# Start-up and tail rescheduling of the fused ConvNeXt block and gate kernel: early statistics for image 0, image 1 prepared inside the first up-projections, borrowed buffers, and work split between ScalarE and VectorE

A Trainium2 kernel in Tile, reviewed for correctness before it was run.

## The reference

~~~python
import numpy as np
import jax
import jax.numpy as jnp
def _softmax(x, axis=-1):
    return jax.nn.softmax(x, axis=axis)
def _gelu(x):
    return jax.nn.gelu(x, approximate=True)
def _silu(x):
    return jax.nn.silu(x)
def _sigmoid(x):
    return jax.nn.sigmoid(x)
def _layernorm(x, axis=-1, eps=1e-5):
    m = jnp.mean(x, axis=axis, keepdims=True)
    v = jnp.var(x, axis=axis, keepdims=True)
    return (x - m) / jnp.sqrt(v + eps)
def _scatter_add(tgt, idx, src, axis=0):
    return tgt.at[idx].add(src)
def _segment_sum(src, seg, n):
    return jax.ops.segment_sum(src, seg, n)
kernel_name = 'mk_conv_seq_d2_conv_nchw384_93e2cc'
def setup_inputs(seed: int = 0):
    np.random.seed(seed)
    _w = jnp.asarray
    def _rec_inputs():
        import jax
        import jax.numpy as jnp
        _gk = jax.random.key(seed)
        x = 7.572e-06 + 1 * jax.random.normal(jax.random.fold_in(_gk, 1), (32, 384, 28, 28), jnp.float32)
        return x
    x = _rec_inputs()
    def _L0_conv_setup():
        import jax, jax.numpy as jnp
        import numpy as np
        C = 384
        H = 4 * C
        EPS_LN = 1e-06
        EPS_GRN = 1e-06
        key = jax.random.key(seed)
        ks = jax.random.split(key, 8)
        x = jax.random.normal(ks[0], (32, C, 28, 28), dtype=jnp.float32)
        dw_w = jax.random.normal(ks[1], (C, 1, 7, 7), dtype=jnp.float32) * 0.02
        dw_b = jnp.zeros((C,), dtype=jnp.float32)
        ln_g = jnp.ones((C,), dtype=jnp.float32)
        ln_b = jnp.zeros((C,), dtype=jnp.float32)
        w1 = jax.random.normal(ks[2], (C, H), dtype=jnp.float32) * 0.02
        b1 = jnp.zeros((H,), dtype=jnp.float32)
        grn_g = jnp.zeros((H,), dtype=jnp.float32)
        grn_b = jnp.zeros((H,), dtype=jnp.float32)
        w2 = jax.random.normal(ks[3], (H, C), dtype=jnp.float32) * 0.02
        b2 = jnp.zeros((C,), dtype=jnp.float32)
        return {'x': x, 'dw_w': dw_w, 'dw_b': dw_b, 'ln_g': ln_g, 'ln_b': ln_b, 'w1': w1, 'b1': b1, 'grn_g': grn_g, 'grn_b': grn_b, 'w2': w2, 'b2': b2}
    _L0_conv_all = _L0_conv_setup()
    _L0_conv_in = {k: v for k, v in _L0_conv_all.items() if k in ('dw_w', 'dw_b', 'ln_g', 'ln_b', 'w1', 'b1', 'grn_g', 'grn_b', 'w2', 'b2', )}
    del _L0_conv_all
    def _L1_conv_setup():
        import jax, jax.numpy as jnp
        import numpy as np
        B, C, H, W_SP = (32, 384, 64, 64)
        R = 8
        STD = 0.02
        key = jax.random.key(seed)
        ks = jax.random.split(key, 6)
        return {'x': jax.random.normal(ks[0], (B, C, H, W_SP), dtype=jnp.float32), 'W1': jax.random.normal(ks[1], (R, C), dtype=jnp.float32) * STD, 'W2_1': jax.random.normal(ks[2], (R, C // R), dtype=jnp.float32) * STD, 'W2_2': jax.random.normal(ks[3], (R,), dtype=jnp.float32) * STD, 'W3': jax.random.normal(ks[4], (R, C), dtype=jnp.float32) * STD, 'Wfc': jax.random.normal(ks[5], (C, 3 * R), dtype=jnp.float32) * STD}
    _L1_conv_all = _L1_conv_setup()
    _L1_conv_in = {k: v for k, v in _L1_conv_all.items() if k in ('W1', 'W2_1', 'W2_2', 'W3', 'Wfc', )}
    del _L1_conv_all
    return {
        "x": x,
        "L0_conv_dw_w": _L0_conv_in["dw_w"],
        "L0_conv_dw_b": _L0_conv_in["dw_b"],
        "L0_conv_ln_g": _L0_conv_in["ln_g"],
        "L0_conv_ln_b": _L0_conv_in["ln_b"],
        "L0_conv_w1": _L0_conv_in["w1"],
        "L0_conv_b1": _L0_conv_in["b1"],
        "L0_conv_grn_g": _L0_conv_in["grn_g"],
        "L0_conv_grn_b": _L0_conv_in["grn_b"],
        "L0_conv_w2": _L0_conv_in["w2"],
        "L0_conv_b2": _L0_conv_in["b2"],
        "L1_conv_W1": _L1_conv_in["W1"],
        "L1_conv_W2_1": _L1_conv_in["W2_1"],
        "L1_conv_W2_2": _L1_conv_in["W2_2"],
        "L1_conv_W3": _L1_conv_in["W3"],
        "L1_conv_Wfc": _L1_conv_in["Wfc"],
    }
def reference(x, L0_conv_dw_w, L0_conv_dw_b, L0_conv_ln_g, L0_conv_ln_b, L0_conv_w1, L0_conv_b1, L0_conv_grn_g, L0_conv_grn_b, L0_conv_w2, L0_conv_b2, L1_conv_W1, L1_conv_W2_1, L1_conv_W2_2, L1_conv_W3, L1_conv_Wfc):
    import jax
    import jax.numpy as jnp
    def _L0_conv_ref(x, dw_w, dw_b, ln_g, ln_b, w1, b1, grn_g, grn_b, w2, b2):
        import jax, jax.numpy as jnp
        import numpy as np
        C = 384
        H = 4 * C
        EPS_LN = 1e-06
        EPS_GRN = 1e-06
        residual = x
        y = jax.lax.conv_general_dilated(x, dw_w, window_strides=(1, 1), padding=[(3, 3), (3, 3)], dimension_numbers=('NCHW', 'OIHW', 'NCHW'), feature_group_count=C)
        y = y + dw_b[None, :, None, None]
        y = jnp.transpose(y, (0, 2, 3, 1))
        mu = jnp.mean(y, axis=-1, keepdims=True)
        var = jnp.mean(jnp.square(y - mu), axis=-1, keepdims=True)
        y = (y - mu) * jax.lax.rsqrt(var + EPS_LN) * ln_g + ln_b
        y = jnp.einsum('bhwc,cf->bhwf', y, w1) + b1
        y = jax.nn.gelu(y, approximate=False)
        gx = jnp.sqrt(jnp.sum(jnp.square(y), axis=(1, 2), keepdims=True))
        nx = gx / (jnp.mean(gx, axis=-1, keepdims=True) + EPS_GRN)
        y = grn_g * (y * nx) + grn_b + y
        y = jnp.einsum('bhwf,fc->bhwc', y, w2) + b2
        y = jnp.transpose(y, (0, 3, 1, 2))
        return residual + y
    def _L1_conv_ref(x, W1, W2_1, W2_2, W3, Wfc):
        import jax, jax.numpy as jnp
        import numpy as np
        B, C, H, W_SP = (32, 384, 64, 64)
        R = 8
        STD = 0.02
        b, c, h, w = x.shape
        r = W1.shape[0]
        avg = jnp.mean(x, axis=(2, 3))
        mx = jnp.max(x, axis=(2, 3))
        mn = jnp.min(x, axis=(2, 3))
        avg_out = avg @ W1.T
        max_out = jnp.einsum('brg,rg->br', mx.reshape(b, r, c // r), W2_1) * W2_2
        min_out = mn @ W3.T
        combined = jnp.concatenate([avg_out, max_out, min_out], axis=1)
        logits = combined @ Wfc.T
        return jax.nn.sigmoid(logits[:, :, None, None] + x)
    def _gn(v, G=32, eps=1e-5):
        B_, C_, H_, W_ = v.shape
        g = v.reshape(B_, G, C_ // G, H_, W_)
        m = jnp.mean(g, axis=(2, 3, 4), keepdims=True)
        s = jnp.var(g, axis=(2, 3, 4), keepdims=True)
        return ((g - m) / jnp.sqrt(s + eps)).reshape(v.shape)
    def _ln_c(v, eps=1e-6):
        m = jnp.mean(v, axis=1, keepdims=True)
        s = jnp.var(v, axis=1, keepdims=True)
        return (v - m) / jnp.sqrt(s + eps)
    def _ln_t(v, eps=1e-5):
        m = jnp.mean(v, axis=-1, keepdims=True)
        s = jnp.var(v, axis=-1, keepdims=True)
        return (v - m) / jnp.sqrt(s + eps)
    def _to_tokens(v):
        B_, C_, H_, W_ = v.shape
        return v.reshape(B_, C_, H_ * W_).transpose(0, 2, 1)
    def _from_tokens(t, like):
        B_, C_, H_, W_ = like.shape
        return t.transpose(0, 2, 1).reshape(B_, C_, H_, W_)
    x = _L0_conv_ref(x, L0_conv_dw_w, L0_conv_dw_b, L0_conv_ln_g, L0_conv_ln_b, L0_conv_w1, L0_conv_b1, L0_conv_grn_g, L0_conv_grn_b, L0_conv_w2, L0_conv_b2)
    x = _L1_conv_ref(x, L1_conv_W1, L1_conv_W2_1, L1_conv_W2_2, L1_conv_W3, L1_conv_Wfc)
    return x
~~~

## The kernel before

This version passed the check below.

~~~python
from contextlib import ExitStack
import concourse.bass as bass
import concourse.tile as tile
from concourse import mybir
from concourse.masks import make_identity
from concourse._compat import with_exitstack
F32 = mybir.dt.float32
AF = mybir.ActivationFunctionType
ALU = mybir.AluOpType
AX = mybir.AxisListType
P = 128
C = 384
CB = C // P
FF = 4 * C
FB = FF // P
HW = 28
NT = HW * HW
NH = NT // 2
RH = HW // 2
R = 8
EPS = 1e-6
RW = 4
NJ = HW // RW
PW = P // RW
XC = 32
TC = 8
YC = 16
NB = P // XC
REACH = 3 * PW
MW = P + 2 * REACH
FL = MW + P
NLAST = XC // YC
FORMS = (
    ("p", None, "2b", "1b", ALU.subtract),
    ("q", None, "1a", "1b", ALU.add),
    ("w", "1b", "0b", "1b", ALU.add),
    ("r", None, "q", "2b", ALU.subtract),
    ("s", None, "r", "2a", ALU.subtract),
    ("t", None, "0b", "q", ALU.add),
    ("u", None, "t", "0a", ALU.add),
    ("v", None, "u", "2a", ALU.subtract),
    ("x", "0a", "v", "w", ALU.subtract),
    ("z", "0b", "v", "2b", ALU.subtract),
)
EARLY = 7
SLOTS = 6
STEPS = (
    ("0b", "+10-11", "G", 1, "-0b+1b"),
    ("0a", "+00", "D", 1, "-1a+0a"),
    ("p", "-20+21", "B", 1, "-2b"),
    ("s", "-02", "E", 1, "+0a"),
    ("r", "+02-20+21", "B", 0, "+2a"),
    ("2a", "-02+20+22", "E", 0, "+2a"),
    ("1a", "+01+20-21", "B", 0, "+0a"),
    ("t", "+00+10-11", "C", 1, "+0b"),
    ("x", "+20", "A", 1, "+2a"),
    ("u", "-00-10-12", "C", 0, "-1a"),
    ("v", "-12-20", "A", 0, "+1a"),
    ("w", "-11+20", "F", 1, "+1a-1b"),
    ("z", "+12", "A", 0, "-1b"),
    ("q", "+00-01-02+10-11", "B", 0, "-0b"),
    ("2b", "+12+20-21-22", "A", 0, "-2b"),
)
NS = len(STEPS)
UPSTEPS = (
    ("x", "+20", "A", 1, (("A", "copy", "2a"),)),
    ("p", "+20-21", "B", 1, (("B", "copy", "2b"),)),
    ("s", "-02", "C", 1, (("C", "copy", "0a"),)),
    ("v", "-12-20", "A", 0, (("A", "sub", "2b"),)),
    ("r", "-02+20-21", "B", 0, (("B", "sub", "2a"),)),
    ("2a", "-02+20+22", "C", 0, (("C", "add", "2a"),)),
    ("w", "-11+20", "A", 0, (("A", "copy", "E"),)),
    ("1a", "-01-20+21", "B", 0, (("B", "rsub", "E"),)),
    ("z", "-12", "D", 1, (("D", "add", "2b"),)),
    ("0b", "-10+11", "A", 0, (("A", "copy", "1b"), ("D", "rsub", "1b"))),
    ("0a", "-00", "B", 0, (("B", "sub", "0a"),)),
    ("t", "+00+10-11", "H", 1, (("H", "add", "E"),)),
    ("q", "-00+01+02-10+11", "A", 0, (("A", "plus", "0b"),)),
    ("u", "+00+10+12", "B", 0, (("B", "minus", "1a"),)),
    ("2b", "-12-20+21+22", "F", 1, (("F", "add", "2b"),)),
)
KT = FB // 3
def terms(text):
    return [
        (1 if text[i] == "+" else -1, int(text[i + 1]), text[i + 2])
        for i in range(0, len(text), 3)
    ]
@with_exitstack
def convnext_gate_kernel(
    ctx: ExitStack,
    tc: tile.TileContext,
    x: bass.AP,
    dw_w: bass.AP,
    cvec: bass.AP,
    w1: bass.AP,
    fvec: bass.AP,
    w2: bass.AP,
    aw: bass.AP,
    w22: bass.AP,
    wfcT: bass.AP,
    out: bass.AP,
):
    nc = tc.nc
    B = x.shape[0]
    N = NJ * B
    const = ctx.enter_context(tc.tile_pool(name="const", bufs=1))
    dram = ctx.enter_context(tc.tile_pool(name="dram", bufs=1, space=bass.MemoryType.DRAM))
    smp = ctx.enter_context(tc.tile_pool(name="smp", bufs=3))
    pss = ctx.enter_context(tc.tile_pool(name="pss", bufs=1, space=bass.MemoryType.PSUM))
    def small(name):
        return pss.tile([P, 512], F32, tag="small", name=name)
    fs = [dram.tile([P, FL], F32, name=f"fs_{cb}") for cb in range(CB)]
    NY = C // YC
    yd = dram.tile([P, NY - NLAST, B, NJ * YC], F32, name="yd")
    u1d = dram.tile([KT, P, NS, P], F32, name="u1d")
    u2d = dram.tile([NS, P, KT * P], F32, name="u2d")
    yl = dram.tile([P, NLAST, B, NJ * YC], F32, name="yl")
    dww = const.tile([P, CB, 49], F32, name="dww")
    nc.sync.dma_start(dww, dw_w.rearrange("(cb p) t -> p cb t", p=P))
    ident = const.tile([P, P], F32, name="ident")
    make_identity(nc, ident)
    cv = const.tile([P, 5, CB], F32, name="cv")
    nc.sync.dma_start(cv, cvec.rearrange("v (cb p) -> p v cb", p=P))
    _, lng_t, lnb_t, b2_t, w21_t = (cv[:, i, :] for i in range(5))
    fv = const.tile([P, 3, FB], F32, name="fv")
    b1_t, gg_t, gb_t = (fv[:, i, :] for i in range(3))
    ones_f = const.tile([P, P], F32, name="ones_f")
    nc.gpsimd.memset(ones_f, 1.0 / FF)
    eps_t = const.tile([P, 1], F32, name="eps_t")
    nc.gpsimd.memset(eps_t, EPS)
    yip = ctx.enter_context(tc.tile_pool(name="yip", bufs=1))
    yis = {}
    with ExitStack() as one:
        tp = one.enter_context(tc.tile_pool(name="tp", bufs=1))
        xip = one.enter_context(tc.tile_pool(name="xip", bufs=4))
        xtp = one.enter_context(tc.tile_pool(name="xtp", bufs=2))
        ufp = one.enter_context(tc.tile_pool(name="ufp", bufs=2))
        ycp = one.enter_context(tc.tile_pool(name="ycp", bufs=2))
        psx = one.enter_context(tc.tile_pool(name="psx", bufs=3, space=bass.MemoryType.PSUM))
        psc = one.enter_context(tc.tile_pool(name="psc", bufs=4, space=bass.MemoryType.PSUM))
        dwb = tp.tile([P, C], F32, name="dwb")
        nc.sync.dma_start(dwb, cvec[0:1, :].broadcast_to([P, C]))
        w1s = tp.tile([P, CB, FF], F32, name="w1s")
        w2s = tp.tile([P, FB, C], F32, name="w2s")
        tab = tp.tile([P, CB, FL], F32, name="tab")
        nc.vector.memset(tab, 0.0)
        t0 = REACH + P - 1 - 3 * PW - 3
        for cb in range(CB):
            nc.vector.tensor_copy(
                tab[:, cb, t0 : t0 + 7 * PW].rearrange("p (y x) -> p y x", x=PW)[:, :, :7],
                dww[:, cb, :].rearrange("p (y x) -> p y x", x=7),
            )
            nc.sync.dma_start(fs[cb], tab[:, cb, :])
        NT2 = 3
        T0 = P - REACH
        tmat = [tp.tile([P, TC, T0 + MW], F32, name=f"tmat_{i}") for i in range(NT2)]
        for t in tmat:
            nc.gpsimd.memset(t[:, :, :T0], 0.0)
        NK = C // TC
        def load_t(s):
            base = fs[s * TC // P]
            c0 = s * TC % P
            nc.sync.dma_start(
                tmat[s % NT2][:, :, T0:],
                bass.AP(
                    tensor=base.tensor,
                    offset=base.offset + c0 * FL,
                    ap=[[1, P], [FL, TC], [1, MW]],
                ),
            )
        NPAD = 2
        xpad = [tp.tile([P, HW, PW], F32, name=f"xpad_{i}") for i in range(NPAD)]
        for t in xpad:
            nc.gpsimd.memset(t[:, :, HW:], 0.0)
        NX = C // XC
        NG = B // NB
        GT = NX * NG
        xis = {}
        def load_x(i):
            k, g = divmod(i, NG)
            t = xis[i] = xip.tile([P, NT], F32, tag="xi", name=f"xi_{i}")
            base = x[g * NB, k * XC : k * XC + 1, :]
            nc.sync.dma_start(
                t,
                bass.AP(
                    tensor=base.tensor,
                    offset=base.offset,
                    ap=[[NT, XC], [C * NT, NB], [1, NT]],
                ),
            )
        def pad_x(i):
            nc.gpsimd.tensor_copy(
                xpad[i % NPAD][:, :, :HW], xis.pop(i).rearrange("p (r w) -> p r w", w=HW)
            )
        def turn_x(i, h, xt):
            g = i % NG
            xv = xt.rearrange("p c (j b) -> p j c b", j=NJ)
            j0, j1 = 4 * h, min(NJ, 4 * h + 4)
            pt = psx.tile([P, 4, P], F32, tag="pt", name=f"pt_{i}_{h}")
            for j in range(j0, j1):
                nc.tensor.transpose(
                    pt[:, j - j0, :],
                    xpad[i % NPAD][:, j * RW : (j + 1) * RW, :].rearrange("p r w -> p (r w)"),
                    ident,
                )
            nc.vector.tensor_copy(
                xv[:, j0:j1, :, g * NB : (g + 1) * NB],
                pt[:, : j1 - j0, :].rearrange("p j (c q) -> p j c q", q=NB),
            )
        def new_xt(k):
            return xtp.tile([P, XC, N], F32, tag="xt", name=f"xt_{k}")
        w1v = w1s.rearrange("p k (t m c) -> p t k m c", m=3, c=P)
        w2v = w2s.rearrange("p (t k) (m c) -> p t k m c", k=3, m=CB)
        def form_w(name, wv, text, dst):
            t = ufp.tile([P, KT, P], F32, tag="uf", name=name)
            for n, (sg, m, k) in enumerate(terms(text)):
                blk = wv[:, :, int(k), m, :]
                if n == 0:
                    nc.gpsimd.tensor_scalar(t, blk, float(sg), None, ALU.mult)
                else:
                    nc.gpsimd.tensor_tensor(t, t, blk, ALU.add if sg > 0 else ALU.subtract)
            nc.sync.dma_start(dst, t)
        for s in range(2):
            load_t(s)
        for i in range(4):
            load_x(i)
        nc.sync.dma_start(w1s, w1.rearrange("(cb p) f -> p cb f", p=P))
        xt = new_xt(0)
        for i in range(NG):
            pad_x(i)
            if i + 4 < GT:
                load_x(i + 4)
            for h in range(2):
                turn_x(i, h, xt)
        nc.sync.dma_start(w2s, w2.rearrange("(fb p) c -> p fb c", p=P))
        nc.sync.dma_start(fv, fvec.rearrange("v (fb p) -> p v fb", p=P))
        SK = XC // TC
        GS = NG // SK
        for s in range(NK):
            k, si = divmod(s, SK)
            if s + 2 < NK:
                load_t(s + 2)
            if si == 0:
                xn = new_xt(k + 1) if k + 1 < NX else None
            if s % 2 == 0:
                kt = s // 2
                yc = ycp.tile([P, B, NJ, YC], F32, tag="yc", name=f"yc_{kt}")
            t = tmat[s % NT2]
            for c2 in range(TC // 2):
                pc = psc.tile([P, 2, 256], F32, tag="pc", name=f"pc_{s}_{c2}")
                for ci in range(2):
                    c = 2 * c2 + ci
                    xc = xt[:, si * TC + c, :]
                    nc.tensor.matmul(pc[:, ci, :N], t[:, c, P : 2 * P], xc, start=True, stop=False)
                    nc.tensor.matmul(
                        pc[:REACH, ci, : N - B], t[:, c, 2 * P :], xc[:, B:], start=False, stop=False
                    )
                    nc.tensor.matmul(
                        pc[:, ci, B:N], t[:, c, :P], xc[:, : N - B], start=False, stop=True
                    )
                cc = s * TC + 2 * c2
                cy = cc % YC
                if c2 % 2:
                    nc.vector.tensor_tensor(
                        yc[:, :, :, cy : cy + 2].rearrange("p b j c -> p c j b"),
                        pc[:, :, :N].rearrange("p c (j b) -> p c j b", j=NJ),
                        dwb[:, cc : cc + 2].unsqueeze(2).unsqueeze(3).to_broadcast([P, 2, NJ, B]),
                        ALU.add,
                    )
                else:
                    for ci in range(2):
                        nc.scalar.activation(
                            yc[:, :, :, cy + ci].rearrange("p b j -> p j b"),
                            pc[:, ci, :N].rearrange("p (j b) -> p j b", j=NJ),
                            AF.Identity,
                            bias=dwb[:, cc + ci : cc + ci + 1],
                            scale=1.0,
                        )
                if xn is not None:
                    g, h = divmod(si * (TC // 2) + c2, 2)
                    i = (k + 1) * NG + g
                    if h == 0:
                        pad_x(i)
                        if i + 4 < GT:
                            load_x(i + 4)
                    turn_x(i, h, xn)
            if s % 2:
                yv = yc.rearrange("p b j c -> p b (j c)")
                if kt < NY - NLAST:
                    nc.sync.dma_start(yd[:, kt], yv)
                else:
                    nc.sync.dma_start(yl[:, kt - (NY - NLAST)], yv)
                    nc.vector.tensor_copy(yis[0][:, kt], yc[:, 0])
                if kt == NY - NLAST - 1:
                    yi = yis[0] = yip.tile([P, NY, NJ, YC], F32, tag="yi", name="yi_0")
                    nc.sync.dma_start(
                        yi[:, : NY - NLAST].rearrange("p k j c -> p k (j c)"), yd[:, :, 0, :]
                    )
            if si == SK - 1:
                xt = xn
            i = s // 2 - 2
            if 0 <= i < NS:
                if s % 2 == 0:
                    form_w(f"u1_{i}", w1v, UPSTEPS[i][1], u1d[:, :, i, :].rearrange("t p c -> p t c"))
                else:
                    form_w(
                        f"u2_{i}", w2v, STEPS[i][1], u2d[i].rearrange("p (t c) -> p t c", c=P)
                    )
    xp = ctx.enter_context(tc.tile_pool(name="xp", bufs=2))
    ynp = ctx.enter_context(tc.tile_pool(name="ynp", bufs=3))
    accp = ctx.enter_context(tc.tile_pool(name="accp", bufs=1))
    yp = ctx.enter_context(tc.tile_pool(name="yp", bufs=2))
    dp = ctx.enter_context(tc.tile_pool(name="dp", bufs=SLOTS))
    up1 = ctx.enter_context(tc.tile_pool(name="up1", bufs=2))
    up2 = ctx.enter_context(tc.tile_pool(name="up2", bufs=6))
    tep = ctx.enter_context(tc.tile_pool(name="tep", bufs=2))
    junkp = ctx.enter_context(tc.tile_pool(name="junkp", bufs=1))
    psz = ctx.enter_context(tc.tile_pool(name="psz", bufs=7, space=bass.MemoryType.PSUM))
    def bank(name):
        return psz.tile([P, 512], F32, tag="pz", name=name)
    gate = const.tile([P, 3, CB, 3 * R], F32, name="gate")
    nc.vector.memset(gate, 0.0)
    awt = const.tile([P, 2, CB, R], F32, name="awt")
    nc.sync.dma_start(awt, aw.rearrange("v (cb p) r -> p v cb r", p=P))
    nc.vector.tensor_scalar(gate[:, 0, :, 0:R], awt[:, 0], 1.0 / NT, None, ALU.mult)
    nc.vector.tensor_copy(gate[:, 2, :, 2 * R : 3 * R], awt[:, 1])
    w22b = const.tile([P, R], F32, name="w22b")
    nc.sync.dma_start(w22b, w22.broadcast_to([P, R]))
    grp = const.tile([P, CB, R], F32, name="grp")
    for cb in range(CB):
        nc.vector.tensor_scalar(grp[:, cb, :], w22b, w21_t[:, cb : cb + 1], None, ALU.mult)
    G = C // R
    grp_a = const.tile([P, CB, R], F32, name="grp_a")
    nc.gpsimd.affine_select(
        out=grp_a, in_=grp, pattern=[[P, CB], [-G, R]], compare_op=ALU.is_ge,
        fill=0.0, base=0, channel_multiplier=1,
    )
    grp_b = const.tile([P, CB, R], F32, name="grp_b")
    nc.gpsimd.affine_select(
        out=grp_b, in_=grp_a, pattern=[[-P, CB], [G, R]], compare_op=ALU.is_ge,
        fill=0.0, base=G - 1, channel_multiplier=-1,
    )
    nc.vector.tensor_copy(gate[:, 1, :, R : 2 * R], grp_b)
    wfc = const.tile([3 * R, C], F32, name="wfc")
    nc.sync.dma_start(wfc, wfcT)
    x_tiles, yts, sts, accs, pts, feats = {}, {}, {}, {}, {}, {}
    ssqs, gscs, gates, ys, ops = {}, {}, {}, {}, {}
    def load_x(b):
        xt = x_tiles[b] = xp.tile([P, CB, NT], F32, tag="x", name=f"x_{b}")
        nc.sync.dma_start(xt, x[b].rearrange("(cb p) n -> p cb n", p=P))
    def load_y(b):
        yi = yis[b] = yip.tile([P, NY, NJ, YC], F32, tag="yi", name=f"yi_{b}")
        yk = yi.rearrange("p k j c -> p k (j c)")
        nc.sync.dma_start(yk[:, : NY - NLAST], yd[:, :, b, :])
        nc.sync.dma_start(yk[:, NY - NLAST :], yl[:, :, b, :])
    def stats(b):
        bs = smp.tile([P, NJ, 6], F32, tag="bs", name=f"bs_{b}")
        mv = sts[b] = smp.tile([P, NJ, 2], F32, tag="mv", name=f"mv_{b}")
        for j in range(NJ):
            nc.vector.bn_stats(bs[:, j, :], yis[b][:, :, j, :])
        for j in range(NJ):
            nc.vector.bn_aggr(mv[:, j, :], bs[:, j, :])
    def std(b):
        mv = sts[b]
        sd = smp.tile([P, NJ], F32, tag="sd", name=f"sd_{b}")
        nc.scalar.activation(sd, mv[:, :, 1], AF.Sqrt, bias=eps_t, scale=1.0)
        rstd = smp.tile([P, NJ], F32, tag="rstd", name=f"rstd_{b}")
        nc.vector.reciprocal(rstd, sd)
        nmr = smp.tile([P, NJ], F32, tag="nmr", name=f"nmr_{b}")
        nc.vector.scalar_tensor_tensor(nmr, mv[:, :, 0], -1.0, rstd, ALU.mult, ALU.mult)
        sts[b] = rstd, nmr
    def turn(b, j):
        rstd, nmr = sts[b]
        h = j // 4
        if j == 0:
            accs[b] = accp.tile([P, CB, NT], F32, tag="acc", name=f"acc_{b}")
        if j % 4 == 0:
            pts[b] = [bank(f"py_{b}_{h}_{cb}") for cb in range(CB)]
        yn = ynp.tile([P, C], F32, tag="yn", name=f"yn_{b}_{j}")
        nc.scalar.activation(
            yn.rearrange("p (k c) -> p k c", c=YC), yis[b][:, :, j, :],
            AF.Identity, bias=nmr[:, j : j + 1], scale=rstd[:, j : j + 1],
        )
        for cb in range(CB):
            nc.tensor.transpose(
                pts[b][cb][:, j % 4 * P : (j % 4 + 1) * P], yn[:, cb * P : (cb + 1) * P], ident
            )
        if j % 4 < 3 and j < NJ - 1:
            return
        for cb in range(CB):
            nc.scalar.activation(
                accs[b][:, cb, h * 4 * RW * HW : (j + 1) * RW * HW].rearrange(
                    "p (r w) -> p r w", w=HW
                ),
                pts[b][cb][:, : (j % 4 + 1) * P]
                .rearrange("p (j q) -> p j q", q=P)[:, :, ::-1]
                .rearrange("p j (r w) -> p j r w", w=PW)[:, :, :, :HW],
                AF.Identity,
                bias=lnb_t[:, cb : cb + 1],
                scale=lng_t[:, cb : cb + 1],
            )
    def forms_up(b):
        acc = accs.pop(b)
        o = feats[b] = {
            f"{k}{'ab'[h]}": acc[:, k, h * NH : (h + 1) * NH] for k in range(CB) for h in range(2)
        }
        af = accp.tile([P, len(FORMS) - 1, NH], F32, tag="af", name=f"af_{b}")
        n = 0
        for name, place, in0, in1, op in FORMS:
            if name == "w":
                d = o[place]
            else:
                d = af[:, n, :]
                n += 1
            nc.gpsimd.tensor_tensor(d, o[in0], o[in1], op)
            o[name] = d
    def run(hooks, key):
        for fn in hooks.get(key, ()):
            fn()
    def gelu(b, f):
        y = ys[b][:, f, :]
        nc.scalar.activation(y, y, AF.Gelu, bias=b1_t[:, f : f + 1], scale=1.0)
    def square(b, f):
        if f == 0:
            ssqs[b] = smp.tile([P, FB], F32, tag="ssq", name=f"ssq_{b}")
        junk = junkp.tile([P, NT], F32, tag="junk", name=f"junk_{b}_{f}")
        nc.scalar.activation(junk, ys[b][:, f, :], AF.Square, accum_out=ssqs[b][:, f : f + 1])
    def up(b):
        o = feats.pop(b)
        ym = ys[b] = yp.tile([P, FB, NT], F32, tag="y", name=f"y_{b}")
        for t in range(KT):
            wt = up1.tile([P, NS, P], F32, tag="u1", name=f"u1_{b}_{t}")
            nc.sync.dma_start(wt, u1d[t])
            banks = {}
            z = {
                f"{m}{'ab'[h]}": ym[:, 3 * t + m, h * NH : (h + 1) * NH]
                for m in range(3)
                for h in range(2)
            }
            z["E"] = tep.tile([P, NH], F32, tag="te", name=f"te_{b}_{t}")
            for i, (opnd, _, bk, first, acts) in enumerate(UPSTEPS):
                if first:
                    banks[bk] = bank(f"ph_{b}_{t}_{bk}")
                nc.tensor.matmul(
                    banks[bk][:, :NH], wt[:, i, :], o[opnd],
                    start=(first == 1), stop=True, skip_group_check=True,
                )
                for src, how, to in acts:
                    p, d = banks[src][:, :NH], z[to]
                    if how == "copy":
                        nc.scalar.activation(d, p, AF.Identity)
                    elif how == "add":
                        nc.vector.tensor_tensor(d, d, p, ALU.add)
                    elif how == "sub":
                        nc.vector.tensor_tensor(d, d, p, ALU.subtract)
                    elif how == "rsub":
                        nc.vector.tensor_tensor(d, p, d, ALU.subtract)
                    elif how == "plus":
                        nc.vector.tensor_tensor(d, p, z["E"], ALU.add)
                    else:
                        nc.vector.tensor_tensor(d, p, z["E"], ALU.subtract)
                if i in (3, 7, 11):
                    m = (i - 3) // 4
                    if t >= 1:
                        gelu(b, 3 * (t - 1) + m)
                    if t >= 2:
                        square(b, 3 * (t - 2) + m)
    def grn(b):
        ssq = ssqs.pop(b)
        gx = smp.tile([P, FB], F32, tag="gx", name=f"gx_{b}")
        nc.scalar.activation(gx, ssq, AF.Sqrt)
        gs = smp.tile([P, 1], F32, tag="gs", name=f"gs_{b}")
        nc.vector.tensor_reduce(gs, gx, AX.X, ALU.add)
        pg = small(f"pg_{b}")
        nc.tensor.matmul(pg[:, 0:1], ones_f, gs, start=True, stop=True)
        ge = smp.tile([P, 1], F32, tag="ge", name=f"ge_{b}")
        nc.vector.tensor_scalar(ge, pg[:, 0:1], EPS, None, ALU.add)
        gr = smp.tile([P, 1], F32, tag="gr", name=f"gr_{b}")
        nc.vector.reciprocal(gr, ge)
        gn = smp.tile([P, FB], F32, tag="gn", name=f"gn_{b}")
        nc.vector.scalar_tensor_tensor(gn, gx, gr, gg_t, ALU.mult, ALU.mult)
        gsc = gscs[b] = smp.tile([P, FB], F32, tag="gsc", name=f"gsc_{b}")
        nc.vector.tensor_scalar(gsc, gn, 1.0, None, ALU.add)
    def scale(b, f):
        y = ys[b][:, f, :]
        nc.scalar.activation(
            y, y, AF.Identity, bias=gb_t[:, f : f + 1], scale=gscs[b][:, f : f + 1]
        )
    def forms(b, n0, n1):
        yv = ys[b].rearrange("p (t k) n -> p t k n", k=3)
        if n0 == 0:
            o = ops[b] = {}
            for k in range(3):
                for h in range(2):
                    o[f"{k}{'ab'[h]}"] = yv[:, :, k, h * NH : (h + 1) * NH]
        o = ops[b]
        for name, place, in0, in1, op in FORMS[n0:n1]:
            if place is None:
                d = dp.tile([P, KT, NH], F32, tag="d", name=f"d_{name}_{b}")
            else:
                d = o[place]
            nc.gpsimd.tensor_tensor(d, o[in0], o[in1], op)
            o[name] = d
    def down(b, hooks):
        xt = x_tiles.pop(b)
        o = ops[b]
        st = smp.tile([P, 2, CB], F32, tag="st", name=f"st_{b}")
        sh = smp.tile([P, CB, 2], F32, tag="sh", name=f"sh_{b}")
        left = {}
        for step in STEPS:
            for _, m, h in terms(step[4]):
                left[m, h] = left.get((m, h), 0) + 1
        made = EARLY
        banks = {}
        for i, (opnd, _, bk, first, reads) in enumerate(STEPS):
            while opnd not in o:
                forms(b, made, made + 1)
                made += 1
            wt = up2.tile([P, KT, P], F32, tag="u2", name=f"u2_{b}_{i}")
            nc.sync.dma_start(wt.rearrange("p t c -> p (t c)"), u2d[i])
            if first:
                banks[bk] = bank(f"pz_{b}_{bk}")
            pz = banks[bk]
            for t in range(KT):
                nc.tensor.matmul(
                    pz[:, :NH],
                    wt[:, t, :],
                    o[opnd][:, t, :],
                    start=(first == 1 and t == 0),
                    stop=(t == KT - 1),
                    skip_group_check=True,
                )
            for sg, m, hn in terms(reads):
                h = "ab".index(hn)
                xh = xt[:, m, h * NH : (h + 1) * NH]
                op = ALU.add if sg > 0 else ALU.subtract
                left[m, hn] -= 1
                if left[m, hn]:
                    nc.vector.tensor_tensor(xh, xh, pz[:, :NH], op)
                    continue
                nc.vector.scalar_tensor_tensor(
                    xh, xh, b2_t[:, m : m + 1], pz[:, :NH], ALU.add, op,
                    accum_out=sh[:, m, h : h + 1],
                )
                if not left[m, "ab"[1 - h]]:
                    nc.vector.tensor_reduce(st[:, 0, m : m + 1], xt[:, m, :], AX.X, ALU.max)
                    nc.vector.tensor_reduce(st[:, 1, m : m + 1], xt[:, m, :], AX.X, ALU.min)
            run(hooks, i)
        ys.pop(b)
        ops.pop(b)
        gates[b] = xt, st, sh
    def gate_store(b):
        xt, st, sh = gates.pop(b)
        pa = small(f"pa_{b}")
        cols = [(0, cb, sh[:, cb, h : h + 1]) for cb in range(CB) for h in range(2)]
        cols += [(v, cb, st[:, v - 1, cb : cb + 1]) for v in (1, 2) for cb in range(CB)]
        for n, (v, cb, col) in enumerate(cols):
            nc.tensor.matmul(
                pa[: 3 * R, 0:1], gate[:, v, cb, :], col,
                start=(n == 0), stop=(n == len(cols) - 1),
            )
        comb = smp.tile([3 * R, 1], F32, tag="comb", name=f"comb_{b}")
        nc.vector.tensor_copy(comb, pa[: 3 * R, 0:1])
        pl = small(f"pl_{b}")
        for cb in range(CB):
            nc.tensor.matmul(
                pl[:, cb : cb + 1], wfc[:, cb * P : (cb + 1) * P], comb, start=True, stop=True
            )
        lg = smp.tile([P, CB], F32, tag="lg", name=f"lg_{b}")
        nc.vector.tensor_copy(lg, pl[:, :CB])
        for cb in range(CB):
            nc.scalar.activation(
                xt[:, cb, :], xt[:, cb, :], AF.Sigmoid, bias=lg[:, cb : cb + 1], scale=1.0
            )
        nc.scalar.dma_start(out[b].rearrange("(cb p) n -> p cb n", p=P), xt)
    def beside(b):
        hooks = {}
        def at(step, fn, *args):
            hooks.setdefault(step, []).append(lambda: fn(*args))
        n = b + 1
        if n < B:
            for m in range(3):
                at(0, gelu, n, FB - 3 + m)
        if b + 2 < B:
            for j in range(NJ):
                at((0, 0, 1, 1, 2, 2, 3)[j], turn, b + 2, j)
            at(3, forms_up, b + 2)
        if b + 3 < B:
            at(3, load_y, b + 3)
        if n < B:
            for i in range(6):
                at(4 + i // 2, square, n, FB - 6 + i)
        if b + 3 < B:
            at(8, stats, b + 3)
            at(8, std, b + 3)
        if n < B:
            at(8, grn, n)
        if b >= 1:
            at(9, gate_store, b - 1)
        if b >= 1 and n < B:
            at(9, load_x, n)
        if n < B:
            for f in range(FB):
                at(10 + f // 3, scale, n, f)
            at(NS - 1, forms, n, 0, EARLY)
        return hooks
    stats(0)
    std(0)
    for j in range(NJ):
        turn(0, j)
    forms_up(0)
    if B > 1:
        load_y(1)
        stats(1)
    up(0)
    for b in range(min(2, B)):
        load_x(b)
    for f in range(FB - 3, FB):
        gelu(0, f)
    if B > 1:
        std(1)
        for j in range(NJ):
            turn(1, j)
        forms_up(1)
    for f in range(FB - 6, FB):
        square(0, f)
    grn(0)
    for f in range(FB):
        scale(0, f)
    forms(0, 0, EARLY)
    if B > 2:
        load_y(2)
        stats(2)
        std(2)
    for b in range(B):
        if b + 1 < B:
            up(b + 1)
        down(b, beside(b))
    gate_store(B - 1)
def kernel(**inputs):
    import numpy as np
    import concourse.bacc as bacc
    from concourse.bass_utils import run_bass_kernel_spmd
    def arr(name):
        return np.asarray(inputs[name])
    x = arr("x")
    B = x.shape[0]
    L0, L1 = "L0_conv_", "L1_conv_"
    arrays = {
        "x": x.reshape(B, C, NT),
        "dw_w": arr(L0 + "dw_w").reshape(C, 49),
        "cvec": np.stack(
            [arr(L0 + n) for n in ("dw_b", "ln_g", "ln_b", "b2")] + [arr(L1 + "W2_1").reshape(C)]
        ),
        "w1": arr(L0 + "w1"),
        "fvec": np.stack([arr(L0 + n) for n in ("b1", "grn_g", "grn_b")]),
        "w2": arr(L0 + "w2"),
        "aw": np.stack([arr(L1 + "W1").T, arr(L1 + "W3").T]),
        "w22": arr(L1 + "W2_2").reshape(1, R),
        "wfcT": arr(L1 + "Wfc").T,
    }
    arrays = {f"in_{k}": np.ascontiguousarray(v) for k, v in arrays.items()}
    nc = bacc.Bacc("TRN2", target_bir_lowering=False, num_devices=1)
    args = [
        nc.dram_tensor(k, v.shape, mybir.dt.from_np(v.dtype), kind="ExternalInput").ap()
        for k, v in arrays.items()
    ]
    args.append(nc.dram_tensor("out_0", (B, C, NT), F32, kind="ExternalOutput").ap())
    with tile.TileContext(nc) as tc:
        convnext_gate_kernel(tc, *args)
    r = run_bass_kernel_spmd(nc, [arrays], core_ids=[0])
    return r.results[0]["out_0"].reshape(B, C, HW, HW)
~~~

## The change

The change shortens the serial stretches at both ends of the kernel. Image 0's layer-norm statistics are gathered while the convolution finishes. Image 1's normalisation and transforms run inside `up(0)`, and image 0's GELU, GRN, scaling and forms run inside `up(1)`, with VectorE sharing the affine work. Image 1's features borrow slots from the `x` and `d` tags, and the last image's first forms borrow the idle `acc` and `af` buffers, so its preparation can start earlier. The final store is issued per channel block.

~~~diff
--- before.py
+++ after.py
@@ -244,8 +244,11 @@
                 xn = new_xt(k + 1) if k + 1 < NX else None
             if s % 2 == 0:
                 kt = s // 2
                 yc = ycp.tile([P, B, NJ, YC], F32, tag="yc", name=f"yc_{kt}")
+            if s == NK - 2:
+                warm = smp.tile([P, 1], F32, tag="warm", name="warm", bufs=1)
+                nc.scalar.activation(warm, eps_t, AF.Sqrt)
             t = tmat[s % NT2]
             for c2 in range(TC // 2):
                 pc = psc.tile([P, 2, 256], F32, tag="pc", name=f"pc_{s}_{c2}")
                 for ci in range(2):
@@ -288,15 +291,21 @@
                 yv = yc.rearrange("p b j c -> p b (j c)")
                 if kt < NY - NLAST:
                     nc.sync.dma_start(yd[:, kt], yv)
                 else:
-                    nc.sync.dma_start(yl[:, kt - (NY - NLAST)], yv)
+                    i = kt - (NY - NLAST)
+                    for j in range(NJ):
+                        nc.vector.bn_stats(bs0[:, j, 1 + i, :], yc[:, 0, j, :])
                     nc.vector.tensor_copy(yis[0][:, kt], yc[:, 0])
+                    nc.sync.dma_start(yl[:, i], yv)
                 if kt == NY - NLAST - 1:
                     yi = yis[0] = yip.tile([P, NY, NJ, YC], F32, tag="yi", name="yi_0")
                     nc.sync.dma_start(
                         yi[:, : NY - NLAST].rearrange("p k j c -> p k (j c)"), yd[:, :, 0, :]
                     )
+                    bs0 = smp.tile([P, NJ, 1 + NLAST, 6], F32, tag="bs0", name="bs0", bufs=1)
+                    for j in range(NJ):
+                        nc.vector.bn_stats(bs0[:, j, 0, :], yi[:, : NY - NLAST, j, :])
             if si == SK - 1:
                 xt = xn
             i = s // 2 - 2
             if 0 <= i < NS:
@@ -353,12 +362,15 @@
         yk = yi.rearrange("p k j c -> p k (j c)")
         nc.sync.dma_start(yk[:, : NY - NLAST], yd[:, :, b, :])
         nc.sync.dma_start(yk[:, NY - NLAST :], yl[:, :, b, :])
     def stats(b):
-        bs = smp.tile([P, NJ, 6], F32, tag="bs", name=f"bs_{b}")
         mv = sts[b] = smp.tile([P, NJ, 2], F32, tag="mv", name=f"mv_{b}")
-        for j in range(NJ):
-            nc.vector.bn_stats(bs[:, j, :], yis[b][:, :, j, :])
+        if b == 0:
+            bs = bs0.rearrange("p j i v -> p j (i v)")
+        else:
+            bs = smp.tile([P, NJ, 6], F32, tag="bs", name=f"bs_{b}")
+            for j in range(NJ):
+                nc.vector.bn_stats(bs[:, j, :], yis[b][:, :, j, :])
         for j in range(NJ):
             nc.vector.bn_aggr(mv[:, j, :], bs[:, j, :])
     def std(b):
         mv = sts[b]
@@ -368,52 +380,66 @@
         nc.vector.reciprocal(rstd, sd)
         nmr = smp.tile([P, NJ], F32, tag="nmr", name=f"nmr_{b}")
         nc.vector.scalar_tensor_tensor(nmr, mv[:, :, 0], -1.0, rstd, ALU.mult, ALU.mult)
         sts[b] = rstd, nmr
-    def turn(b, j):
+    def affine(eng, out, in_, mul, add):
+        if eng is nc.vector:
+            eng.tensor_scalar(out, in_, mul, add, ALU.mult, ALU.add)
+        else:
+            eng.activation(out, in_, AF.Identity, bias=add, scale=mul)
+    def turn(b, j, norm=nc.scalar, evac=(nc.scalar,) * CB):
         rstd, nmr = sts[b]
         h = j // 4
         if j == 0:
-            accs[b] = accp.tile([P, CB, NT], F32, tag="acc", name=f"acc_{b}")
+            pool, tag = (xp, "x") if b == 1 else (accp, "acc")
+            accs[b] = pool.tile([P, CB, NT], F32, tag=tag, name=f"acc_{b}")
         if j % 4 == 0:
             pts[b] = [bank(f"py_{b}_{h}_{cb}") for cb in range(CB)]
         yn = ynp.tile([P, C], F32, tag="yn", name=f"yn_{b}_{j}")
-        nc.scalar.activation(
-            yn.rearrange("p (k c) -> p k c", c=YC), yis[b][:, :, j, :],
-            AF.Identity, bias=nmr[:, j : j + 1], scale=rstd[:, j : j + 1],
+        affine(
+            norm, yn.rearrange("p (k c) -> p k c", c=YC), yis[b][:, :, j, :],
+            rstd[:, j : j + 1], nmr[:, j : j + 1],
         )
         for cb in range(CB):
             nc.tensor.transpose(
                 pts[b][cb][:, j % 4 * P : (j % 4 + 1) * P], yn[:, cb * P : (cb + 1) * P], ident
             )
         if j % 4 < 3 and j < NJ - 1:
             return
         for cb in range(CB):
-            nc.scalar.activation(
+            affine(
+                evac[cb],
                 accs[b][:, cb, h * 4 * RW * HW : (j + 1) * RW * HW].rearrange(
                     "p (r w) -> p r w", w=HW
                 ),
                 pts[b][cb][:, : (j % 4 + 1) * P]
                 .rearrange("p (j q) -> p j q", q=P)[:, :, ::-1]
                 .rearrange("p j (r w) -> p j r w", w=PW)[:, :, :, :HW],
-                AF.Identity,
-                bias=lnb_t[:, cb : cb + 1],
-                scale=lng_t[:, cb : cb + 1],
-            )
-    def forms_up(b):
+                lng_t[:, cb : cb + 1],
+                lnb_t[:, cb : cb + 1],
+            )
+    def forms_up(b, eng=nc.gpsimd):
         acc = accs.pop(b)
         o = feats[b] = {
             f"{k}{'ab'[h]}": acc[:, k, h * NH : (h + 1) * NH] for k in range(CB) for h in range(2)
         }
-        af = accp.tile([P, len(FORMS) - 1, NH], F32, tag="af", name=f"af_{b}")
+        ns = len(FORMS) - 1
+        if b == 1:
+            aft = [
+                dp.tile([P, KT, NH], F32, tag="d", name=f"af_{b}_{i}") for i in range(-(-ns // KT))
+            ]
+            af = [aft[n // KT][:, n % KT, :] for n in range(ns)]
+        else:
+            aft = accp.tile([P, ns, NH], F32, tag="af", name=f"af_{b}")
+            af = [aft[:, n, :] for n in range(ns)]
         n = 0
         for name, place, in0, in1, op in FORMS:
             if name == "w":
                 d = o[place]
             else:
-                d = af[:, n, :]
+                d = af[n]
                 n += 1
-            nc.gpsimd.tensor_tensor(d, o[in0], o[in1], op)
+            eng.tensor_tensor(d, o[in0], o[in1], op)
             o[name] = d
     def run(hooks, key):
         for fn in hooks.get(key, ()):
             fn()
@@ -424,9 +450,9 @@
         if f == 0:
             ssqs[b] = smp.tile([P, FB], F32, tag="ssq", name=f"ssq_{b}")
         junk = junkp.tile([P, NT], F32, tag="junk", name=f"junk_{b}_{f}")
         nc.scalar.activation(junk, ys[b][:, f, :], AF.Square, accum_out=ssqs[b][:, f : f + 1])
-    def up(b):
+    def up(b, hooks, squares=True):
         o = feats.pop(b)
         ym = ys[b] = yp.tile([P, FB, NT], F32, tag="y", name=f"y_{b}")
         for t in range(KT):
             wt = up1.tile([P, NS, P], F32, tag="u1", name=f"u1_{b}_{t}")
@@ -462,10 +488,11 @@
                 if i in (3, 7, 11):
                     m = (i - 3) // 4
                     if t >= 1:
                         gelu(b, 3 * (t - 1) + m)
-                    if t >= 2:
+                    if t >= 2 and squares:
                         square(b, 3 * (t - 2) + m)
+                run(hooks, (t, i))
     def grn(b):
         ssq = ssqs.pop(b)
         gx = smp.tile([P, FB], F32, tag="gx", name=f"gx_{b}")
         nc.scalar.activation(gx, ssq, AF.Sqrt)
@@ -480,13 +507,11 @@
         gn = smp.tile([P, FB], F32, tag="gn", name=f"gn_{b}")
         nc.vector.scalar_tensor_tensor(gn, gx, gr, gg_t, ALU.mult, ALU.mult)
         gsc = gscs[b] = smp.tile([P, FB], F32, tag="gsc", name=f"gsc_{b}")
         nc.vector.tensor_scalar(gsc, gn, 1.0, None, ALU.add)
-    def scale(b, f):
+    def scale(b, f, eng=nc.scalar):
         y = ys[b][:, f, :]
-        nc.scalar.activation(
-            y, y, AF.Identity, bias=gb_t[:, f : f + 1], scale=gscs[b][:, f : f + 1]
-        )
+        affine(eng, y, y, gscs[b][:, f : f + 1], gb_t[:, f : f + 1])
     def forms(b, n0, n1):
         yv = ys[b].rearrange("p (t k) n -> p t k n", k=3)
         if n0 == 0:
             o = ops[b] = {}
@@ -494,9 +519,18 @@
                 for h in range(2):
                     o[f"{k}{'ab'[h]}"] = yv[:, :, k, h * NH : (h + 1) * NH]
         o = ops[b]
         for name, place, in0, in1, op in FORMS[n0:n1]:
-            if place is None:
+            if place is None and b == B - 1 and name in "pqr":
+                if name == "p":
+                    spare = accp.tile([P, len(FORMS) - 1, NH], F32, tag="af", name="spare")
+                    o["room"] = spare
+                elif name == "r":
+                    spare = accp.tile([P, 2 * CB, NH], F32, tag="acc", name="spare_r")
+                else:
+                    spare = o["room"][:, KT:]
+                d = spare[:, :KT, :]
+            elif place is None:
                 d = dp.tile([P, KT, NH], F32, tag="d", name=f"d_{name}_{b}")
             else:
                 d = o[place]
             nc.gpsimd.tensor_tensor(d, o[in0], o[in1], op)
@@ -550,8 +584,9 @@
         ops.pop(b)
         gates[b] = xt, st, sh
     def gate_store(b):
         xt, st, sh = gates.pop(b)
+        ov = out[b].rearrange("(cb p) n -> p cb n", p=P)
         pa = small(f"pa_{b}")
         cols = [(0, cb, sh[:, cb, h : h + 1]) for cb in range(CB) for h in range(2)]
         cols += [(v, cb, st[:, v - 1, cb : cb + 1]) for v in (1, 2) for cb in range(CB)]
         for n, (v, cb, col) in enumerate(cols):
@@ -571,14 +606,18 @@
         for cb in range(CB):
             nc.scalar.activation(
                 xt[:, cb, :], xt[:, cb, :], AF.Sigmoid, bias=lg[:, cb : cb + 1], scale=1.0
             )
-        nc.scalar.dma_start(out[b].rearrange("(cb p) n -> p cb n", p=P), xt)
+            if b == B - 1:
+                nc.sync.dma_start(ov[:, cb, :], xt[:, cb, :])
+        if b < B - 1:
+            nc.scalar.dma_start(ov, xt)
     def beside(b):
         hooks = {}
         def at(step, fn, *args):
             hooks.setdefault(step, []).append(lambda: fn(*args))
         n = b + 1
+        last = n == B - 1
         if n < B:
             for m in range(3):
                 at(0, gelu, n, FB - 3 + m)
         if b + 2 < B:
@@ -587,55 +626,76 @@
             at(3, forms_up, b + 2)
         if b + 3 < B:
             at(3, load_y, b + 3)
         if n < B:
-            for i in range(6):
-                at(4 + i // 2, square, n, FB - 6 + i)
+            f0 = 0 if b == 0 else FB - 6
+            for i in range(f0, FB):
+                at((i - f0) // 3 if last else 4 + (i - f0) // (2 if b else 4), square, n, i)
         if b + 3 < B:
             at(8, stats, b + 3)
             at(8, std, b + 3)
         if n < B:
-            at(8, grn, n)
-        if b >= 1:
+            at(2 if last else 8, grn, n)
+        if b >= 1 and not last:
             at(9, gate_store, b - 1)
-        if b >= 1 and n < B:
-            at(9, load_x, n)
+        if n < B:
+            at(9 if b else 0, load_x, n)
         if n < B:
             for f in range(FB):
-                at(10 + f // 3, scale, n, f)
-            at(NS - 1, forms, n, 0, EARLY)
+                at((2 if last else 10) + f // 3, scale, n, f)
+            if last:
+                at(6, forms, n, 0, 4)
+                at(9, forms, n, 4, EARLY)
+            else:
+                at(NS - 1, forms, n, 0, EARLY)
+        if b >= 1 and last:
+            at(7, gate_store, b - 1)
         return hooks
+    def start_hooks():
+        h0, h1 = {}, {}
+        def at(h, t, i, fn, *args):
+            h.setdefault((t, i), []).append(lambda: fn(*args))
+        V, A = nc.vector, nc.scalar
+        if B > 1:
+            at(h0, 0, 8, stats, 1)
+            at(h0, 0, 8, std, 1)
+            for j in range(NJ):
+                at(h0, 1, 1 + 2 * j, turn, 1, j, V)
+            at(h0, 1, NS - 1, forms_up, 1)
+        if B > 2:
+            at(h0, 2, 6, load_y, 2)
+        for m in range(3):
+            at(h1, 0, 1 + 2 * m, gelu, 0, FB - 3 + m)
+        for i in range(6):
+            at(h1, i // 5, (8, 10, 11, 12, 13, 0)[i], square, 0, FB - 6 + i)
+        if B > 2:
+            at(h1, 0, 5, stats, 2)
+        at(h1, 1, 1, grn, 0)
+        if B > 2:
+            at(h1, 1, 1, std, 2)
+        for f in range(FB):
+            at(h1, 1 + (6 + f) // 12, (6 + f) % 12, scale, 0, f, A if f % 2 else V)
+        at(h1, 2, 8, forms, 0, 0, EARLY)
+        return h0, h1
+    h0, h1 = start_hooks()
     stats(0)
     std(0)
     for j in range(NJ):
-        turn(0, j)
-    forms_up(0)
+        turn(0, j, (nc.scalar, nc.vector)[j % 2], (nc.scalar, nc.vector, nc.scalar))
+    forms_up(0, nc.vector)
     if B > 1:
         load_y(1)
-        stats(1)
-    up(0)
-    for b in range(min(2, B)):
-        load_x(b)
-    for f in range(FB - 3, FB):
-        gelu(0, f)
+    up(0, h0)
+    load_x(0)
     if B > 1:
-        std(1)
-        for j in range(NJ):
-            turn(1, j)
-        forms_up(1)
-    for f in range(FB - 6, FB):
-        square(0, f)
-    grn(0)
-    for f in range(FB):
-        scale(0, f)
-    forms(0, 0, EARLY)
-    if B > 2:
-        load_y(2)
-        stats(2)
-        std(2)
+        up(1, h1, squares=False)
+    else:
+        for fs in h1.values():
+            for fn in fs:
+                fn()
     for b in range(B):
-        if b + 1 < B:
-            up(b + 1)
+        if b >= 1 and b + 1 < B:
+            up(b + 1, {})
         down(b, beside(b))
     gate_store(B - 1)
 def kernel(**inputs):
     import numpy as np
~~~

## The check

The check is the build for the chip, then a run in the instruction-level simulator with its race detector on. The run must end, and the outputs must be finite and agree with the reference within bounds. The ways it can end:

A. it passes
B. a data race: two accesses to the same memory (SBUF, PSUM or DRAM) that nothing orders, a PSUM bank conflict among them
C. a semaphore race: a wait that different increments can meet, or an increment or clear that is not ordered with a wait and can change what the wait sees
D. deadlock or hang: instructions wait on each other for ever, whether the build finds the cycle, the simulator stops, or the run times out
E. NaN or inf turns up in an output or on the way
F. wrong values: finite, but they differ from the reference by more than the check allows
G. a read of memory that was never written or still holds another tile's data, or an access out of bounds
H. the build refuses the kernel: no space, an operand or instruction that the hardware rules do not allow, or a check of the builder such as low-precision accumulation
I. the chip stops the program with an error

## The review, before the run

**SBUF space.** This is tight, so it was counted per partition.
- Phase two pools: xp 18816, ynp 4608, accp 23520, yp 75264, dp 37632, up1 15360, up2 12288, tep 3136 and junkp 3136, together 193760.
- Outer pools: yip 10752, const about 4800, smp about 2496.
- New: `warm` 32 and `bs0` 512, each with `bufs=1`. The total is about 212352.
- The Trainium skill's SBUF page leaves 224 − 16, about 208 KiB. It fits with about 500 bytes to spare. At the pool's three buffers the two tags would not fit, so `bufs=1` must be honoured.

**Statistics of image 0.** `bs0[:, j, 0]` covers `yi[:, :22, j, :]`, 352 values. Slots 1 and 2 cover 16 values each from `yc[:, 0, j, :]`, and 352 + 32 = 384. All 18 values per j are written before `stats(0)`. `bn_aggr` must weight the groups by their counts. They are unequal here for the first time, which leaves a small value risk.

**`x` tag, 2 slots.** The order of first writes is acc_1 (in `up(0)`), x_0, x_1, x_2. x_1 loads at step 0 of `down(0)`, after all `up(1)` matmuls that read acc_1. x_2 follows `gate_store(0)`. In the tail, `gate_store(29)` at step 7 precedes `load_x(31)` at step 9.

**`d` tag, 6 slots.**
- `forms_up(1)` takes ceil(9/4) = 3 tiles. `forms(0, 0, EARLY)` at (2, 8) of `up(1)` needs six more, so p, q and r fit and s, t and u wait for `up(1)` to end.
- Nothing left in `up(1)` uses GpSimd; its remaining work is on PE, ScalarE, VectorE and SP. The wait therefore resolves.
- In `down(30)`, p, s, r and t have been consumed by step 7 and v takes one slot. Three remain for s, t and u of image 31 at step 9, exactly enough.

**`acc` and `af` of the last image.** `spare` holds p in `[:KT]` and q in `[KT:2*KT]` of 9 slices. `spare_r` has the same bytes as acc. Both former tiles were last read in `up(31)`, which precedes `down(30)`.

**PSUM, 7 banks.** In `up(0)` at t=1, A, B and three `py` banks are live when C arrives, making 6. The first `py` group is evacuated at i=7. The second starts at i=9 with A and B, making 5. H comes after D is released. No allocation needs a bank whose release lies later in program order.

**`yi`, 1 slot.** `load_y(1)` follows `turn(0)`. `load_y(2)` at (2, 6) follows the last `turn(1)` at (1, 13). `load_y(3)` follows `turn(2)`.

**Hook order.**
- Image 0: GELU 9–11 in (0, 1..5), squares 6–11 through (1, 0), `grn` at (1, 1), scales from (1, 6) to (2, 5), forms at (2, 8).
- Image 1: `squares=False` in `up(1)`, then f0 = 0 gives all twelve squares at steps 4–6, before `grn` at 8.
- Image 31: squares at steps 0–1 after its GELUs, `grn` then scales at steps 2–5, forms at 6 and 9. Every image is gated and stored once.

**Operands.** `affine` on VectorE uses two fp32 [P, 1] scalars and one tensor input, so the VectorE page's rule on two inputs in different quadrants does not apply. In-place scaling overlaps exactly. Identity with scale and bias is the same arithmetic up to rounding.

**Least trusted place.** The VectorE evacuation in `turn(0)` sends a [P, 4, 4, 28] reversed PSUM view to a [P, 16, 28] output. ScalarE accepted these unequal shapes with equal counts, and `tensor_scalar` must do the same. `eng is nc.vector` must also hold by identity. Both concern the builder, and nothing shown contradicts them.

**Races.** Every new access goes through tracked tiles, with no hand-written semaphores and no new hand-built access pattern.

A 0.81, B 0.01, C 0.01, D 0.04, E 0.01, F 0.03, G 0.02, H 0.06, I 0.01

Forecast: A

## The result

The version passed the check.

## An earlier try

An earlier version of this change deadlocked:

~~~text
DeadlockException: Deadlock detected!
Tile u2_31_1_18461 (needed by I-18462, InstDMACopy from kernel.py::545) is waiting for a slot of tag 'u2' of pool 'up2' (bufs=6); all of that tag's slots are held by u2_30_10_18406, u2_30_11_18413, u2_30_12_18423, u2_30_14_18441, u2_30_8_18389, u2_31_0_18452.
Tile d_u_31_18351 (needed by I-18352, InstTensorTensor from kernel.py::527) is waiting for a slot of tag 'd' of pool 'dp' (bufs=6); all of that tag's slots are held by d_p_31_18340, d_q_31_18342, d_r_31_18345, d_s_31_18347, d_t_31_18349, d_u_30_18057.
If the tiles on a line above must be live at the same time, raise bufs= for their tag or give some of them another tag.
  line 717, in kernel: with tile.TileContext(nc) as tc:
~~~

From that version to this one:

~~~diff
--- before.py
+++ after.py
@@ -520,7 +520,16 @@
                     o[f"{k}{'ab'[h]}"] = yv[:, :, k, h * NH : (h + 1) * NH]
         o = ops[b]
         for name, place, in0, in1, op in FORMS[n0:n1]:
-            if place is None:
+            if place is None and b == B - 1 and name in "pqr":
+                if name == "p":
+                    spare = accp.tile([P, len(FORMS) - 1, NH], F32, tag="af", name="spare")
+                    o["room"] = spare
+                elif name == "r":
+                    spare = accp.tile([P, 2 * CB, NH], F32, tag="acc", name="spare_r")
+                else:
+                    spare = o["room"][:, KT:]
+                d = spare[:, :KT, :]
+            elif place is None:
                 d = dp.tile([P, KT, NH], F32, tag="d", name=f"d_{name}_{b}")
             else:
                 d = o[place]
@@ -628,12 +637,16 @@
             at(2 if last else 8, grn, n)
         if b >= 1 and not last:
             at(9, gate_store, b - 1)
-        if b >= 1 and n < B:
-            at(9, load_x, n)
+        if n < B:
+            at(9 if b else 0, load_x, n)
         if n < B:
             for f in range(FB):
                 at((2 if last else 10) + f // 3, scale, n, f)
-            at(6 if last else NS - 1, forms, n, 0, EARLY)
+            if last:
+                at(6, forms, n, 0, 4)
+                at(9, forms, n, 4, EARLY)
+            else:
+                at(NS - 1, forms, n, 0, EARLY)
         if b >= 1 and last:
             at(7, gate_store, b - 1)
         return hooks
@@ -649,7 +662,7 @@
                 at(h0, 1, 1 + 2 * j, turn, 1, j, V)
             at(h0, 1, NS - 1, forms_up, 1)
         if B > 2:
-            at(h0, 2, 0, load_y, 2)
+            at(h0, 2, 6, load_y, 2)
         for m in range(3):
             at(h1, 0, 1 + 2 * m, gelu, 0, FB - 3 + m)
         for i in range(6):
@@ -672,8 +685,7 @@
     if B > 1:
         load_y(1)
     up(0, h0)
-    for b in range(min(2, B)):
-        load_x(b)
+    load_x(0)
     if B > 1:
         up(1, h1, squares=False)
     else:
~~~

## Which parts matter

Each of these was run through the same check:

- the change without its part at lines 498 to 575 (from `if place is None:`) of the kernel before: passed the check

## Why

**The `d` tag at the tail.** This is the place an earlier try got wrong.
- In code order, `d_u_30` is written first, by the `NS - 1` hook of `down(29)`.
- In the earlier try, `d_u_31` came next, in `at(6 if last else NS - 1, forms, n, 0, EARLY)`, the step 6 hook of `down(30)`.
- `v` of image 30 came last. `while opnd not in o:` makes it at step 8, because step 8 is the first to need `x`.

`v` is `u - 2a`, so `u_30` stays live until `v_30` is written. `u_31` was waiting for a slot and `u_30` held one. `v_30` uses the same tag and could not be first written before `u_31`. That closes the cycle, and the tool's second line shows it: five tiles of image 31 and `d_u_30` hold the six slots. The `u2` line follows from it, since the held `u2_30_8` belongs to step 8, which needs `x` and therefore `v`.

This version asks for `s`, `t` and `u` of image 31 only in `at(9, forms, n, 4, EARLY)`, after `v_30` in code. By then `p`, `s`, `r` and `t` of image 30 have had their last readers, and `v` has taken one of those four slots. Three slots are free even before `u_30` lets go.

**What the borrowed buffers add.** The run without lines 498 to 575 had no `spare`, no `spare_r` and no per-block final store, and it passed. The borrow is therefore not needed for the build to succeed.

Counted without it, `p`, `q` and `r` of image 31 take the slots of `p`, `s` and `r` of image 30. `v_30` then takes `t_30`'s slot and `s_31` takes `u_30`'s. `t_31` and `u_31` share what `q_30` and `v_30` free. `v_30` is freed only after `z_30`, which stands later in code on GpSimd, so that pass fits ready work being moved ahead of a waiting instruction.

By the same count, the borrow without the split would also have avoided the cycle, because only `s`, `t` and `u` would precede `v_30`, in three free slots (not run).

**The borrow is sound where it is used.** `af_31` and `acc_31` are last read in `up(31)`, which stands before `down(30)`. `o["room"][:, KT:]` starts q at slice 4 of 9, clear of p. A slice starting below KT would have let q overwrite p.

**The `x` tag.** `acc_1` holds one of two slots until `up(1)` ends. `at(9 if b else 0, load_x, n)` puts the load of `x_1` after that. The earlier try coded it before `up(1)`. Its report does not name `x`, so whether this move was needed is not shown. The same holds for moving `load_y(2)` to (2, 6).

**PSUM.** In `up(0)` at t=1 at most six of seven `pz` banks are live in code order: A, B, C and three `py`, then A, B, H and three `py`. `at(h0, 1, 1 + 2 * j, turn, 1, j, V)` leaves the first group evacuated at step 7, before the second opens at step 9.

**Numbers.** `bs0` covers 352 + 16 + 16 values. The pass fits `bn_aggr` weighting its groups by count, but nothing shown states its rule. `affine` passes `mul` then `add` to mult then add, the same formula as the ScalarE form.

**Space.** The count gave 212352 bytes of about 208 KiB, and the build accepted it. With three buffers for `bs0` and `warm` the count would exceed the limit (not run).

## On a chip

No run on a chip is shown. The added `warm` Sqrt may change which activation table set is active near the end of the convolution; the Trainium skill's page "ScalarE: Activation LUTs" says a function missing from the active set gives wrong, smooth-looking results without a fault, and that the back end normally places the needed loads. The speed gain the change aims at is likewise not shown.

## The review in hindsight

The forecast was right. The deciding step was the count in the `d` tag: "p, s, r and t have been consumed by step 7 and v takes one slot. Three remain for s, t and u of image 31 at step 9". It puts `v` of image 30 ahead of image 31's last three forms, which the deadlocked try lacked.

The review did not name the cycle that the step numbers avoid: `u_30` stays live until `v_30` is written, and `v_30` shares the tag with `u_31`. Stating it would have shown that the split and the borrowed buffers are two separate remedies, and that the split should be enough without the borrow, as the left-out run fits. "Exactly enough" also leaves out that `u_30`'s last readers stand before the step 9 hook, so one more slot comes free.

The place it trusted least, the unequal shapes in the VectorE evacuation, was accepted by the build and gave right values. The space count and the `bufs=1` point are consistent with the build's acceptance, which does not confirm the byte figures.

## What to carry to other kernels

When a change moves the next image's buffers earlier, list every first write of that tag in code order, including tiles made lazily inside the current image's loop. If a held tile is freed only by writing another tile of the same tag, the requests coded before that write, and the write itself, must all find slots that come free without it. Splitting the early request so that its last three tiles fall after the lazy tile passed here even without the borrowed buffers, so count the slots under each remedy separately.
